# A change to a kernel

A Trainium2 kernel in raw Bass. Each change is traced through the code before it is run; then its result is given, and at the end why.

## The inputs

From the reference program:

~~~python
kernel_name = 'mk_gnn_resnorm_d4_gnn_r8_f6b61e'
~~~

The reference program's inputs, by name, type and shape:

~~~text
x: float32 [12500, 128]
src: int32 [200000]
dst: int32 [200000]
edge_type_200: int32 [200000]
L0_gnn_W: float32 [128, 128]
L1_gnn_W1r: float32 [128, 128]
L1_gnn_W1i: float32 [128, 128]
L1_gnn_b1r: float32 [128]
L1_gnn_b1i: float32 [128]
L1_gnn_t1r: float32 []
L1_gnn_t1i: float32 []
L1_gnn_eb1r: float32 [128]
L1_gnn_eb1i: float32 [128]
L1_gnn_W2r: float32 [128, 128]
L1_gnn_W2i: float32 [128, 128]
L1_gnn_b2r: float32 [128]
L1_gnn_b2i: float32 [128]
L1_gnn_t2r: float32 []
L1_gnn_t2i: float32 []
L1_gnn_eb2r: float32 [128]
L1_gnn_eb2i: float32 [128]
L2_gnn_emb_rel: float32 [200, 128]
L2_gnn_loop_weight: float32 [128, 128]
L2_gnn_attn_fc_w: float32 [128, 384]
L2_gnn_attn_fc2_w: float32 [1, 128]
L3_gnn_W1: float32 [128, 128]
L3_gnn_b1: float32 [128]
L3_gnn_W2: float32 [128, 128]
L3_gnn_b2: float32 [128]
~~~

## The kernel

This version passes the check below. Parts that the changes do not touch are left out, as marked.

~~~python
from contextlib import ExitStack
import numpy as np
import concourse.bass as bass
from concourse import mybir
F32 = mybir.dt.float32
BF16 = mybir.dt.bfloat16
I32 = mybir.dt.int32
U32 = mybir.dt.uint32
ALU = mybir.AluOpType
ACT = mybir.ActivationFunctionType
AX = mybir.AxisListType
P = 128
NODES, EDGES, D = 12500, 200000, 128
RELATIONS = 200
NODE_TILES = -(-NODES // P)
LAST_ROWS = NODES - (NODE_TILES - 1) * P
PADDED_NODES = NODE_TILES * P
EDGE_ROWS = -(-EDGES // P)
STEPS = EDGE_ROWS + NODE_TILES - 1
# ... lines 20 to 23 left out
DEG = 2 * EDGES // NODES
LANE = DEG * P
# ... lines 26 to 32 left out
PIECES = 3
AW = 136
A_DEN, A_NMAX, A_NORM, A_SDST = D, D + 1, D + 2, D + 2 + PIECES
GATHER_WORDS = 2048
GATHER_SLOTS = 14
STEP_SLOTS = 8
TILE_SLOTS = 8
FEW_SLOTS = 4
GATHER_LEAD = 4
T3W = 132
MASK = 2.0 ** 100
NO_MAX = 2.0 ** 80
EPS = 1e-5
ROOT = float(np.sqrt(np.float64(DEG)))
# ... lines 47 to 49 left out
N_LOADS = 3 + 9 + 3 + 5 + 2 + 2 + 4
TURN_BANKS = LANE // (4 * P)
# ... lines 52 to 57 stand in the diff
        self.sem, self.n = sem, 0
    def up(self):
        self.n += 1
        return 1
class Rings:
    def __init__(self, sems, passes):
        self.sems, self.slots, self.base = sems, {}, {}
        used = [0] * len(sems)
        for name, slots, gathers in passes:
            self.slots[name], self.base[name] = slots, list(used)
# ... lines 68 to 88 left out
def sort_table():
    table, buffer, done, turns, turned = [], 0, 0, 0, False
# ... lines 91 to 115 left out
    return table, buffer, done, turns
SORT, SORTED, SORT_DONE, SORT_TURNS = sort_table()
SORT_STAGES = len(SORT) + 1 + DEG // 4
# ... lines 119 to 122 left out
def program(nc, stack, a, out):
    def sb(name, shape, dt=F32):
# ... lines 125 to 133 stand in the diff
    edge_type = sb("edge_type", [P, STEP_COLS], BF16)
    tile_row = sb("tile_row", [1, STEP_COLS], I32)
    gather_ring = sb("gather_ring", [P, GATHER_WORDS])
    onehot = sb("onehot", [P, STEP_SLOTS, P])
    ident = sb("ident", [P, P])
# ... lines 139 to 141 left out
    iota_half = sb("iota_half", [P, P], BF16)
    norm_parts = sb("norm_parts", [P, NODE_TILES, 4], BF16)
    wide_few = sb("wide_few", [P, FEW_SLOTS, 2 * D])
    turned_few = sb("turned_few", [P, FEW_SLOTS, 2 * D])
    narrow_few = sb("narrow_few", [P, FEW_SLOTS, D])
    wide_many, turned_many, narrow_many = (
        keys[0][:, at * TILE_SLOTS * D:(at + n) * TILE_SLOTS * D].rearrange("p (s c) -> p s c", s=TILE_SLOTS)
        for at, n in ((0, 2), (2, 1), (3, 1)))
    small = sb("small", [P, TILE_SLOTS, 16])
# ... lines 151 to 158 left out
    b1 = sb("b1", [P, 2 * D])
    b2 = sb("b2", [P, 2 * D])
    eb1 = sb("eb1", [P, 2 * D])
# ... lines 162 to 165 left out
    inv_deg = sb("inv_deg", [P, NODE_TILES])
    norm_src = sb("norm_src", [P, NODE_TILES])
# ... lines 168 to 171 left out
    first_row = sb("first_row", [P, D])
    bank_all = [stack.enter_context(nc.psum_tensor(f"bank{i}", [P, 512], F32)) for i in range(8)]
# ... lines 174 to 180 stand in the diff
    def x_tile(t):
# ... lines 182 to 188 stand in the diff
    prep_products = sem("tensor_prep_products")
    prep_copies = sem("scalar_prep_copies")
    evolved = sem("scalar_evolution_steps")
    bounds_landed = sem("boundary_rows_landed")
    edges_landed = [sem(f"edge_rows_landed{i}") for i in range(2)]
# ... lines 194 to 200 stand in the diff
    step_summed = sem("step_summed")
    step_added = sem("step_added")
    sort_stepped = sem("sort_steps")
# ... lines 204 to 207 left out
    tile_a = sem("tile_first_product")
    tile_a_copied = sem("tile_first_copied")
    tile_b = sem("tile_second_product")
    tile_b_out = sem("tile_second_out")
    tile_c = sem("tile_third_product")
    tile_c_copied = sem("tile_third_copied")
    tile_d = sem("tile_fourth_product")
    tile_d_out = sem("tile_fourth_out")
    tile_end = sem("tile_vector_end")
    ln_in = sem("norm_input_made")
# ... lines 218 to 221 left out
    ln_out = sem("norm_result_made")
    row_stored = [sem(f"tile_row_stored{i}") for i in range(TILE_SLOTS)]
# ... lines 224 to 229 stand in the diff
    side_loaded = sem("side_src_loaded")
    parts_split = sem("norm_parts_split")
    score_steps = sem("score_split_steps")
# ... lines 233 to 252 left out
    def lap(stage, t):
        return stage * NODE_TILES + t + 1
# ... lines 255 to 314 left out
        for to, name in ((b1[:, 0:D], "L1_gnn_b1r"), (b1[:, D:], "L1_gnn_b1i"), (b2[:, 0:D], "L1_gnn_b2r"),
                         (b2[:, D:], "L1_gnn_b2i"), (eb1[:, 0:D], "L1_gnn_eb1r"), (eb1[:, D:], "L1_gnn_eb1i"),
                         (eb2[:, :], "L1_gnn_eb2r"), (l3b1[:, :], "L3_gnn_b1"), (l3b2[:, :], "L3_gnn_b2")):
# ... lines 318 to 339 left out
        e.iota(row_int, pattern=[[1, P]], base=0, channel_multiplier=0).then_inc(consts_made)
        e.iota(part_int, pattern=[[0, 1]], base=0, channel_multiplier=1).then_inc(consts_made)
        e.iota(j_part_int, pattern=[[P, STEP_GROUPS]], base=0, channel_multiplier=1).then_inc(consts_made)
        e.iota(s_int, pattern=[[1, STEP_COLS]], base=0, channel_multiplier=0).then_inc(consts_made)
# ... lines 344 to 432 left out
        A, B, Q, C, S, SA, CA, TMP, U, POS, NEG, K = range(12)
# ... lines 434 to 529 left out
        for source, rows, n in ((raw_w["L0_gnn_W"], P, 1), (raw_w["L1_gnn_W1r"], P, 1), (raw_w["L1_gnn_W1i"], P, 1),
                                (raw_w["L1_gnn_W2r"], P, 2), (raw_w["L1_gnn_W2i"], P, 2), (emb[0], P, 1),
                                (emb[1][0:REST, :], REST, 1)):
# ... lines 533 to 544 left out
        for rows, targets in ((P, ((w0T[:, :], 1.0),)), (P, ((w1T[:, 0:D], 1.0),)), (P, ((w1T[:, D:], 1.0),)),
                              (P, ((w2T_re[:, 0:D], 1.0), (w2T_im[:, D:], 1.0))),
                              (P, ((w2T_re[:, D:], 1.0), (w2T_im[:, 0:D], -1.0))),
                              (P, ((embT[:, 0:P], 1.0),)), (REST, ((embT[:, P:], 1.0),))):
# ... lines 549 to 568 left out
            e.wait_ge(prep_vector.sem, mark["rest", layer])
# ... lines 570 to 612 left out
    class Registers:
# ... lines 614 to 617 left out
        def parts(self, e, j, *columns):
# ... lines 619 to 621 left out
            scale, rows = (2, acc[:, :].bitcast(BF16)) if self.halves else (1, acc)
# ... lines 623 to 638 left out
    NBRS = SORT_DONE + 2
# ... lines 640 to 649 left out
                    e.wait_ge(prep_vector.sem, mark["keys"])
# ... lines 651 to 680 left out
    def sort_tensor(e):
# ... lines 682 to 695 left out
        for b in range(DEG // 4):
            e.wait_ge(sort_copied, TURN_BANKS * SORT_TURNS)
            e.wait_ge(sort_stepped, NBRS + max(0, b - 3))
            for i in range(4):
                e.transpose(tile_bank[b % 4][:, i * P:(i + 1) * P], by_slot[:, 4 * b + i, :],
                            ident[:, :]).then_inc(sort_turned)
            yield
    def sort_scalar(e):
        for what, b, _, buffer, done, turns, _ in SORT:
            if what == "turn":
                e.wait_ge(sort_stepped, done)
                e.wait_ge(sort_turned, 4 * (TURN_BANKS * turns + b + 1))
                e.activation(keys[1 - buffer][:, b * 4 * P:(b + 1) * 4 * P], tile_bank[b % 4][:, :],
                             ACT.Copy).then_inc(sort_copied)
# ... lines 710 to 715 stand in the diff
    def norm_aggr(e, stage, t, s):
        e.wait_ge(ln_stats, lap(stage, t))
        e.bn_aggr(small[:, s, 6:8], small[:, s, 0:6]).then_inc(ln_aggr)
    def norm_std(e, stage, t, s):
        e.wait_ge(ln_aggr, lap(stage, t))
        e.activation(small[:, s, 8:9], small[:, s, 7:8], ACT.Sqrt, bias=eps[:, :]).then_inc(ln_std)
    def norm_recip(e, stage, t, s):
        e.wait_ge(ln_std, lap(stage, t))
        e.reciprocal(small[:, s, 8:9], small[:, s, 8:9]).then_inc(ln_recip)
    def norm_out(e, stage, t, s, value, result):
        e.wait_ge(ln_recip, lap(stage, t))
        e.tensor_scalar(result, value, small[:, s, 6:7], small[:, s, 8:9], ALU.subtract, ALU.mult).then_inc(ln_out)
# ... lines 728 to 734 stand in the diff
            e.wait_ge(row_stored[s], stored(stage_tiles, t, slots))
# ... lines 736 to 738 left out
    def finish0_vector(e):
        degrees = acc[:, 0:NODE_TILES * AW].rearrange("p (t c) -> p t c", c=AW)[:, :, A_DEN]
# ... lines 741 to 743 left out
        e.reciprocal(inv_deg[:, :], norm_dst[:, :]).then_inc(deg_stepped)
# ... lines 745 to 747 left out
        for now in ends0():
# ... lines 749 to 762 left out
    def finish0_scalar(e):
        e.wait_ge(deg_stepped, 2)
        e.activation(norm_dst[:, :], norm_dst[:, :], ACT.Sqrt).then_inc(deg_rooted)
        for now in ends0():
# ... lines 767 to 772 left out
            if (t := due(now, 6, NODE_TILES, 2)) is not None:
                norm_std(e, 0, t, t % 8)
            if (t := due(now, 3, NODE_TILES, 2)) is not None:
                e.wait_ge(tile_b, t + 1)
                e.activation(narrow_many[:, t % 8, :], bank_all[t % 8][:, P:2 * P], ACT.Relu,
                             scale=inv_deg[:, t:t + 1]).then_inc(tile_b_out)
            if (t := due(now, 1, NODE_TILES, 2)) is not None:
                e.wait_ge(tile_a, t + 1)
                e.activation(turned_many[:, t % 8, 0:P], bank_all[t % 8][:, 0:P], ACT.Copy).then_inc(tile_a_copied)
# ... lines 782 to 787 stand in the diff
                e.matmul(bank_all[t % 8][:, 2 * P:], turned_many[:, t % 8, 0:P], w1T[:, :],
                         start=True, stop=True).then_inc(tile_d)
            if (t := due(now, 9, NODE_TILES, 2)) is not None:
                e.wait_ge(ln_out, lap(0, t))
                e.transpose(bank_all[t % 8][:, 0:P], x_tile(t), ident[:, :]).then_inc(tile_c)
            if (t := due(now, 2, NODE_TILES, 2)) is not None:
                e.wait_ge(tile_a_copied, t + 1)
                e.matmul(bank_all[t % 8][:, P:2 * P], turned_many[:, t % 8, 0:P], w0T[:, :],
                         start=True, stop=True).then_inc(tile_b)
# ... lines 797 to 804 left out
    def window_gpsimd(e, name, rows, width, lap_):
        slots = rings.slots[name]
        for i in range(NODE_TILES * DEG):
            t, k = divmod(i, DEG)
            if i >= slots:
                e.wait_ge(window_summed, lap_ * NODE_TILES * DEG + i - slots + 1)
            e.indirect_dma_start(ring_at(rings.slot(name, i), width, width), None, rows,
                                 bass.IndirectOffsetOnAxis(window_idx[:, k * NODE_TILES + t:k * NODE_TILES + t + 1], 0),
                                 bounds_check=rows.shape[0] - 1, oob_is_err=False).then_inc(
                rings.landed(name, i)[0], 16)
    def window_sum(e, name, width, i):
        t, k = divmod(i, DEG)
        e.wait_ge(*rings.landed(name, i))
        e.matmul(pass_bank[t % 2][:, 0:width], ident[:, :], ring_at(rings.slot(name, i), width, width),
                 start=(k == 0), stop=(k == DEG - 1)).then_inc(window_summed)
    def summed(lap_, t):
# ... lines 821 to 844 stand in the diff
            t, k = divmod(now, DEG)
            t -= 1
            if t < 0:
                yield
# ... lines 849 to 855 stand in the diff
                e.scalar_tensor_tensor(o, h, w[:, 0:1], eb1[:, :], ALU.mult, ALU.add).then_inc(mix_steps)
                e.wait_ge(mix_steps, steps + 1)
                e.scalar_tensor_tensor(o[:, re], h[:, im], w[:, 2:3], o[:, re], ALU.mult, ALU.add).then_inc(mix_steps)
                e.scalar_tensor_tensor(o[:, im], h[:, re], w[:, 1:2], o[:, im], ALU.mult, ALU.add).then_inc(mix_steps)
            if k == 2:
                e.wait_ge(window_summed, summed(0, t))
                e.wait_ge(mix_steps, steps + 3)
                e.scalar_tensor_tensor(o, sums[:, 0:2 * D], w[:, 3:4], o, ALU.mult, ALU.add).then_inc(mix_steps)
                e.wait_ge(mix_steps, steps + 4)
                e.scalar_tensor_tensor(o[:, re], sums[:, im], w[:, 5:6], o[:, re], ALU.mult, ALU.add).then_inc(mix_steps)
                e.scalar_tensor_tensor(o[:, im], sums[:, re], w[:, 4:5], o[:, im], ALU.mult, ALU.add).then_inc(mix_steps)
            if k == 6:
                e.wait_ge(tile_b, lap(1, t))
# ... lines 869 to 874 stand in the diff
                e.scalar_tensor_tensor(y, h[:, re], v[:, 3:4], y, ALU.mult, ALU.add).then_inc(ln_in)
                e.wait_ge(tile_d, lap(1, t))
# ... lines 877 to 882 stand in the diff
        e.wait_ge(tile_end, NODE_TILES)
        for now in range((NODE_TILES + 1) * DEG):
            t, k = divmod(now, DEG)
            if t < NODE_TILES:
                if k == 0 and t >= 2:
                    e.wait_ge(mix_steps, MIX * (t - 2) + 6)
                window_sum(e, "window1", 2 * D, now)
            t -= 1
            if t >= 0:
                s = t % 4
                bank, o = tile_bank[s], turned_few[:, s, :]
# ... lines 894 to 905 left out
        for now in range((NODE_TILES + 1) * DEG):
# ... lines 907 to 926 left out
    def hot_store(which, s):
        words = HIST_COLS * P // 2
        at = (2 * which + s) * words
# ... lines 930 to 992 left out
    def side_scalar(e):
# ... lines 994 to 996 left out
        e.activation(norm_src[:, :], norm_src[:, :], ACT.Sqrt).then_inc(side_rooted)
# ... lines 998 to 1000 left out
    def parts_vector(e):
        e.wait_ge(side_vector.sem, mark["side_end"])
        e.memset(norm_parts[:, :, :], 0.0).then_inc(parts_split)
# ... lines 1004 to 1104 stand in the diff
    edges_hot, nodes_hot = (keys[1][:, 3 * ring_words + i * ring_words // 2:][:, 0:ring_words // 2].bitcast(
        BF16).rearrange("p (s e) -> p s e", s=STEP_SLOTS) for i in range(2))
    ROW_COLS = T3W + 5
# ... lines 1108 to 1117 left out
        return bank_all[s][:, P:P + D + 1]
    def step_norms(s):
# ... lines 1120 to 1126 stand in the diff
            e.indirect_dma_start(ring_at(rings.slot("attention", j), ROW_COLS, T3W), None, attention_rows,
                                 bass.IndirectOffsetOnAxis(src_idx[:, j:j + 1], 0),
                                 bounds_check=PADDED_NODES - 1, oob_is_err=False).then_inc(
# ... lines 1130 to 1136 stand in the diff
                part, norms = late_regs.parts(e, j, (0, D + 1), (A_NORM, A_NORM + PIECES))
                e.wait_ge(a_summed, j + 1)
# ... lines 1139 to 1160 left out
            if (j := due(now, 4, STEPS, 2)) is not None:
                s = j % STEP_SLOTS
                l = step_small[:, s, 0:1]
                row = ring_at(rings.slot("attention", j), ROW_COLS, T3W)
# ... lines 1165 to 1176 left out
    def attention_tensor(e, regs):
        e.wait_ge(score_steps, ACC_READY)
        for now in steps_due():
            if (j := due(now, 14, STEPS, 2)) is not None:
                s = j % STEP_SLOTS
                row = ring_at(rings.slot("attention", j), ROW_COLS, T3W)
# ... lines 1183 to 1194 left out
            if (j := due(now, 3, STEPS, 2)) is not None:
                s = j % STEP_SLOTS
                parts = regs.parts(e, j, *((2 * A_SDST + i, 2 * A_SDST + i + 1) for i in range(PIECES)))
# ... lines 1198 to 1207 left out
        for now in steps_due():
# ... lines 1209 to 1232 left out
    def finish3_vector(e):
# ... lines 1234 to 1243 left out
        e.wait_ge(node_values, 3)
        e.scalar_tensor_tensor(conv_norm, conv_norm, 0.5 / MASK, norm_dst[:, :], ALU.mult, ALU.mult).then_inc(node_values)
# ... lines 1246 to 1251 stand in the diff
                if t == 0:
                    e.wait_ge(first_made, 3)
                e.wait_ge(ln_out, lap(2, t))
                e.scalar_tensor_tensor(v, first_row[:, :], conv_norm[:, t:t + 1], l3b1[:, :], ALU.mult,
                                       ALU.add).then_inc(tile_end)
            if (t := due(now, 6, NODE_TILES, 1)) is not None:
                norm_out(e, 2, t, t % 8, narrow_many[:, t % 8, :], x_tile(t))
# ... lines 1259 to 1262 left out
            if (t := due(now, 2, NODE_TILES, 1)) is not None:
                s = t % 8
                v, row = narrow_many[:, s, :], wide_many[:, s, 0:D]
# ... lines 1266 to 1272 stand in the diff
                    e.wait_ge(row_stored[t % 8], stored(STORES3, t - 8, 8))
                e.scalar_tensor_tensor(narrow_many[:, t % 8, :], acc_part(t, 0, D), inv_den[:, t:t + 1], x_tile(t),
                                       ALU.mult, ALU.add).then_inc(tile_d)
    own3 = [sem(f"attention_row_loaded{i}") for i in range(TILE_SLOTS)]
    def finish3_sync(e):
        e.wait_ge(node_values, 7)
        wait_stored(e, STORES2, 4)
        for t in range(NODE_TILES + 6):
            if t < NODE_TILES:
                if t >= 8:
                    e.wait_ge(row_stored[t % 8], stored(STORES3, t - 8, 8))
                e.dma_start(wide_many[:, t % 8, 0:D], attention_rows[tile_rows(t), 0:D]).then_inc(own3[t % 8], 16)
            if t >= 6:
                i = t - 6
                e.wait_ge(tile_d_out, lap(2, i))
                e.dma_start(conv_rows[tile_rows(i), :], narrow_many[:, i % 8, :]).then_inc(row_stored[i % 8], 16)
# ... lines 1289 to 1295 stand in the diff
        e.wait_ge(a_added, 2 * STEPS)
        e.transpose(bank_all[0][:, 0:P], x_tile(0), ident[:, :]).then_inc(first_turned)
        e.wait_ge(first_made, 2)
        e.matmul(bank_all[0][:, P:2 * P], turned_many[:, 0, 0:P], l3w1[:, :], start=True, stop=True).then_inc(first_turned)
    def finish3_scalar(e):
        for now in ends3(HOPS3):
            if (t := due(now, 8, NODE_TILES, 1)) is not None:
                v = narrow_many[:, t % 8, :]
                e.wait_ge(tile_end, lap(2, t))
# ... lines 1305 to 1315 left out
    def finish4_vector(e):
        e.wait_ge(step_added, 2 * STEPS)
        for now in ends3(HOPS4):
# ... lines 1319 to 1324 left out
            if (t := due(now, 4, NODE_TILES, 1)) is not None:
                s = t % 8
# ... lines 1327 to 1333 stand in the diff
                    e.wait_ge(row_stored[t], stored(STORES3, max(range(t, NODE_TILES, 8)), 8))
                else:
                    e.wait_ge(row_stored[t % 8], stored(STORES4, t - 8, 8))
                e.wait_ge(tile_b, lap(3, t))
                e.scalar_tensor_tensor(narrow_many[:, t % 8, :], bank_all[t % 8][:, P:2 * P], norm_dst[:, t:t + 1],
                                       l3b2[:, :], ALU.mult, ALU.add).then_inc(tile_end)
    def finish4_scalar(e):
        for now in ends3(HOPS4):
# ... lines 1342 to 1349 left out
        for now in ends3(HOPS4):
# ... lines 1351 to 1358 left out
    def finish4_sync(e):
        for t in range(NODE_TILES):
            n = P if t < NODE_TILES - 1 else LAST_ROWS
            e.wait_ge(ln_out, lap(3, t))
            e.dma_start(out[t * P:t * P + n, :], wide_many[0:n, t % 8, 0:D]).then_inc(row_stored[t % 8], 16)
        wait_stored(e, STORES4, 8)
    def vector(e):
        prep_vector_program(e)
        regs = Registers(e, "sum_tile")
        weave(sum_vector(e, "mean", 0, regs), sort_vector(e), STEPS, SORT_STAGES)
# ... lines 1369 to 1375 stand in the diff
        for _ in sum_vector(e, "conv", 1, regs):
            pass
        finish4_vector(e)
    def gpsimd(e):
# ... lines 1380 to 1382 left out
        e.wait_ge(step_added, STEPS)
# ... lines 1384 to 1391 stand in the diff
        e.wait_ge(ring_ones, 2 * GATHER_SLOTS)
        sum_gpsimd(e, "conv", conv_rows, 1)
    def tensor(e):
        prep_tensor_program(e)
        e.wait_ge(prep_vector.sem, mark["setup"])
# ... lines 1397 to 1402 stand in the diff
        for _ in sum_tensor(e, "conv", 1):
            pass
        finish4_tensor(e)
    def scalar(e):
# ... lines 1407 to 1410 left out
        weave(window1_scalar(e), side_scalar(e), NODE_TILES * DEG, SIDE_STEPS)
# ... lines 1412 to 1416 left out
        finish4_scalar(e)
# ... lines 1418 to 1423 stand in the diff
        finish3_sync(e)
# ... lines 1425 to 1436 left out
def kernel(**inputs):
# ... lines 1438 to 1442 left out
    rows = [np.concatenate([np.asarray(inputs[n]), np.full((fill,), v, np.int32)]).reshape(EDGE_ROWS, P)
# ... lines 1444 to 1452 left out
~~~

## The check

Each version is built for the chip and then run in the instruction-level simulator with its race detector on. The run must end, and the outputs must be finite and agree with the reference within bounds. A version can fail by a data race, a semaphore race, a deadlock, NaN or inf, wrong values, a read of memory that it has not written, or a refusal by the build. The simulator fills memory that was never written with NaN and refuses most reads of bytes that still belong to an earlier tile.

## Change 1, to the kernel above

~~~diff
--- before.py
+++ after.py
@@ -52,6 +52,13 @@
 HIST_COLS = 8
 HALF_LOAD = LOAD_COLS // 2
 HIST_GROUPS = HALF_LOAD // HIST_COLS
+ACC_WORDS = (NODE_TILES + 1) * AW
+SPLIT_COLS = 3 * D
+SPLIT_WORDS = NODE_TILES * SPLIT_COLS // 2
+COUNT_WORDS = PADDED_NODES // 2
+GROUPS = LANE // P
+GROUP_COLS = 4 * NODE_TILES
+HOT_GROUPS = 4
 SIDE_STEPS = LOAD_COLS // HIST_COLS + RELATIONS + 10
 class Tally:
     def __init__(self, sem):
@@ -125,9 +132,10 @@
         return stack.enter_context(nc.sbuf_tensor(name, shape, dt))
     def sem(name):
         return stack.enter_context(nc.semaphore(name))
-    x_all = sb("x_all", [P, NODE_TILES * D])
-    acc = sb("acc", [P, (NODE_TILES + 1) * AW])
-    keys = [sb("keys0", [P, LANE]), sb("keys1", [P, LANE])]
+    arena = sb("arena", [P, ACC_WORDS + NODE_TILES * D])
+    acc, x_all = arena[:, 0:ACC_WORDS], arena[:, ACC_WORDS:]
+    keys_all = sb("keys", [P, 2 * LANE])
+    keys = [keys_all[:, 0:LANE], keys_all[:, LANE:]]
     window_idx = sb("window_idx", [P, DEG * NODE_TILES], U32)
     src_idx = sb("src_idx", [P, STEP_COLS], U32)
     dst_local = sb("dst_local", [P, STEP_COLS])
@@ -174,7 +182,9 @@
     pass_bank, tile_bank = bank_all[0:4], bank_all[4:8]
     def table(name, width):
         return nc.dram_tensor(name, (PADDED_NODES, width), F32, kind="Internal").ap()
-    hidden1, hidden2 = table("hidden1", 2 * D), table("hidden2", D)
+    hidden1 = table("hidden1", 2 * D)
+    own_rows, loop_rows = table("own_rows", D), table("loop_rows", D)
+    nbr_rows = nc.dram_tensor("nbr_rows", (P, LANE), F32, kind="Internal").ap()
     attention_rows, conv_rows = table("attention_rows", T3W), table("conv_rows", D)
     def tile_rows(t, n=P):
         return slice(t * P, t * P + n)
@@ -182,7 +192,25 @@
         return x_all[:, t * D:(t + 1) * D]
     def acc_part(t, lo, hi):
         return acc[:, t * AW + lo:t * AW + hi]
-    acc_spare = acc[:, NODE_TILES * AW:NODE_TILES * AW + NODE_TILES]
+    split = arena[:, ACC_WORDS + NODE_TILES * D - SPLIT_WORDS:].bitcast(BF16).rearrange(
+        "p (t c) -> p t c", c=SPLIT_COLS)
+    counts = [a_[:, at:at + COUNT_WORDS].bitcast(BF16).rearrange("p (h w) -> p h w", w=P)
+              for a_, at in ((arena, 0), (keys_all, 2 * LANE - COUNT_WORDS))]
+    nbr_back = arena[:, 0:LANE]
+    entries = window_idx[:, :].bitcast(I32)
+    high_iota = b1[:, 0:GROUP_COLS // 2].bitcast(BF16)
+    high_iota_int = arena[:, LANE:LANE + GROUP_COLS].bitcast(I32)
+    quad_int = arena[:, LANE + GROUP_COLS:LANE + GROUP_COLS + 1].bitcast(I32)
+    quad_base = small[:, TILE_SLOTS - 1, 0:1]
+    digits = small[:, 4:6, :].rearrange("p s c -> p (s c)").bitcast(I32)
+    high_code = [eb1[:, i * GROUPS:(i + 1) * GROUPS] for i in range(2)]
+    low_code = [eb1[:, D + i * GROUPS // 2:D + (i + 1) * GROUPS // 2].bitcast(BF16) for i in range(2)]
+    low_hot = [onehot[:, 4 + 2 * i:6 + 2 * i, :].rearrange("p s e -> p (s e)").bitcast(BF16).rearrange(
+        "p (g e) -> p g e", e=P) for i in range(2)]
+    high_hot = [gather_ring[:, i * HOT_GROUPS * GROUP_COLS // 2:(i + 1) * HOT_GROUPS * GROUP_COLS // 2].bitcast(
+        BF16).rearrange("p (g e) -> p g e", e=GROUP_COLS) for i in range(2)]
+    own_few = onehot[:, 0:FEW_SLOTS, :]
+    score_all = inv_deg
     loaded = sem("inputs_loaded")
     consts_made = sem("pool_constants_made")
     prep_vector = Tally(sem("vector_prep_steps"))
@@ -194,7 +222,7 @@
     x_loaded = sem("x_loaded")
     gathered = [sem(f"gather_landed{i}") for i in range(GATHER_SLOTS)]
     rings = Rings(gathered, (("mean", GATHER_SLOTS, STEPS), ("window1", GATHER_WORDS // (2 * D), NODE_TILES * DEG),
-                             ("window2", GATHER_SLOTS, NODE_TILES * DEG), ("attention", GATHER_SLOTS, STEPS),
+                             ("attention", GATHER_SLOTS, STEPS),
                              ("conv", GATHER_SLOTS, STEPS)))
     ring_ones = sem("ring_ones_set")
     hot_made = sem("onehot_made")
@@ -224,6 +252,23 @@
     own_loaded = [sem(f"tile_row_loaded{i}") for i in range(FEW_SLOTS)]
     window_summed = sem("window_summed")
     mix_steps = sem("layer_mix_steps")
+    split_steps = sem("hidden2_split_steps")
+    own_saved = [sem(f"own_row_saved{i}") for i in range(FEW_SLOTS)]
+    own_back = [sem(f"own_row_back{i}") for i in range(FEW_SLOTS)]
+    loop_stored = [sem(f"loop_row_stored{i}") for i in range(FEW_SLOTS)]
+    nbrs_saved = sem("neighbours_saved")
+    nbrs_loaded = sem("neighbours_loaded")
+    codes_set = sem("pool_code_iotas")
+    codes_made = sem("vector_code_iotas")
+    nbrs_turned = sem("neighbours_turned")
+    nbrs_copied = sem("neighbours_copied")
+    digit_steps = sem("tile_digit_steps")
+    lows_made = sem("low_onehots_made")
+    highs_made = sem("high_onehots_made")
+    built = sem("count_groups_built")
+    counted = sem("count_groups_copied")
+    dense_done = sem("dense_tile_summed")
+    dense_added = sem("dense_tile_added")
     side_vector = Tally(sem("side_vector_steps"))
     side_counted = sem("side_degree_products")
     side_rooted = sem("side_degree_rooted")
@@ -710,6 +755,9 @@
             yield
         for _ in range(1 + DEG // 4):
             yield
+    def sort_sync(e):
+        e.wait_ge(sort_stepped, NBRS)
+        e.dma_start(nbr_rows[:, :], keys[1 - SORTED][:, :]).then_inc(nbrs_saved, 16)
     def norm_stats(e, stage, t, s, value):
         e.wait_ge(ln_in, lap(stage, t))
         e.bn_stats(small[:, s, 0:6], value).then_inc(ln_stats)
@@ -728,7 +776,7 @@
     def stored(stage_tiles, t, slots):
         before = sum(len(range(t % slots, NODE_TILES, n)) if t % slots < n else 0 for n in stage_tiles)
         return 16 * (before + t // slots + 1)
-    STORES0, STORES1, STORES2, STORES3, STORES4 = (), (8,), (8, 4), (8, 4, 4), (8, 4, 4, 8)
+    STORES0, STORES2, STORES3, STORES4 = (), (8,), (8, 4), (8, 4, 8)
     def wait_stored(e, stage_tiles, slots):
         for s in range(slots):
             t = max(range(s, NODE_TILES, slots))
@@ -782,6 +830,7 @@
     def finish0_tensor(e):
         e.wait_ge(step_added, STEPS)
         e.wait_ge(sort_stepped, SORT_END)
+        e.wait_ge(nbrs_saved, 16)
         for now in ends0():
             if (t := due(now, 11, NODE_TILES, 2)) is not None:
                 e.wait_ge(tile_c_copied, t + 1)
@@ -821,24 +870,24 @@
         return (lap_ * NODE_TILES + t + 1) * DEG
     re, im = slice(0, D), slice(D, 2 * D)
     MIX = 7
+    PIECE_STEPS = 5
     def window1_sync(e):
         wait_stored(e, STORES0, 8)
         for t in range(NODE_TILES):
             if t >= 4:
-                e.wait_ge(row_stored[t % 4], stored(STORES1, t - 4, 4))
-                e.wait_ge(tile_end, lap(1, t - 4))
+                e.wait_ge(split_steps, PIECE_STEPS * (t - 3))
             else:
                 e.wait_ge(deg_stepped, 3)
             e.dma_start(wide_few[:, t % 4, :], hidden1[tile_rows(t), :]).then_inc(own_loaded[t % 4], 16)
             if t == 0:
                 e.dma_start(side_raw, src_wide).then_inc(side_loaded, 16)
+                e.dma_start(nbr_back, nbr_rows[:, :]).then_inc(nbrs_loaded, 16)
             if t >= 1:
                 window1_store(e, t - 1)
         window1_store(e, NODE_TILES - 1)
     def window1_store(e, t):
-        e.wait_ge(mix_steps, MIX * (t + 1))
-        e.wait_ge(ln_in, lap(1, t))
-        e.dma_start(hidden2[tile_rows(t), :], narrow_few[:, t % 4, :]).then_inc(row_stored[t % 4], 16)
+        e.wait_ge(tile_end, lap(1, t))
+        e.dma_start(own_rows[tile_rows(t), :], own_few[:, t % 4, :]).then_inc(own_saved[t % 4], 16)
     def window1_vector(e):
         w, v = evo[0], evo[1]
         for now in range((NODE_TILES + 1) * DEG):
@@ -849,7 +898,7 @@
                 continue
             s = t % 4
             sums, bank, h, o = pass_bank[t % 2], tile_bank[s], wide_few[:, s, :], turned_few[:, s, :]
-            y, own = narrow_few[:, s, :], acc_part(t, 0, D)
+            y, own = narrow_few[:, s, :], own_few[:, s, :]
             steps = MIX * t
             if k == 1:
                 e.wait_ge(own_loaded[s], 16 * (t // 4 + 1))
@@ -869,6 +918,8 @@
                 e.tensor_tensor(h, bank[:, 2 * D:], b2[:, :], ALU.add).then_inc(tile_c_copied)
             if k == 8:
                 e.wait_ge(tile_b_out, lap(1, t))
+                if t >= 4:
+                    e.wait_ge(own_saved[s], 16 * (t // 4))
                 e.scalar_tensor_tensor(own, h[:, re], v[:, 0:1], x_tile(t), ALU.mult, ALU.add).then_inc(tile_d)
                 e.tensor_scalar(y, h[:, im], v[:, 5:6], None, ALU.mult).then_inc(mix_steps)
                 e.wait_ge(mix_steps, steps + 7)
@@ -877,6 +928,22 @@
                 e.scalar_tensor_tensor(own, h[:, im], v[:, 2:3], own, ALU.mult, ALU.add).then_inc(tile_c)
                 e.wait_ge(tile_c, lap(1, t))
                 e.tensor_tensor(own, own, eb2[:, :], ALU.add).then_inc(tile_end)
+            if k == 10:
+                e.wait_ge(ln_in, lap(1, t))
+                e.wait_ge(tile_end, lap(1, t))
+                e.tensor_copy(split[:, t, 0:D], y).then_inc(split_steps)
+            if k == 12:
+                e.wait_ge(split_steps, PIECE_STEPS * t + 1)
+                e.tensor_tensor(h[:, re], y, split[:, t, 0:D], ALU.subtract).then_inc(split_steps)
+            if k == 14:
+                e.wait_ge(split_steps, PIECE_STEPS * t + 2)
+                e.tensor_copy(split[:, t, D:2 * D], h[:, re]).then_inc(split_steps)
+            if k == 16:
+                e.wait_ge(split_steps, PIECE_STEPS * t + 3)
+                e.tensor_tensor(h[:, im], h[:, re], split[:, t, D:2 * D], ALU.subtract).then_inc(split_steps)
+            if k == 18:
+                e.wait_ge(split_steps, PIECE_STEPS * t + 4)
+                e.tensor_copy(split[:, t, 2 * D:], h[:, im]).then_inc(split_steps)
             yield
     def window1_tensor(e):
         e.wait_ge(deg_stepped, 3)
@@ -1004,101 +1071,225 @@
         e.wait_ge(parts_split, 1)
         e.tensor_copy(norm_parts[:, :, 0], norm_src[:, :]).then_inc(parts_split)
         e.wait_ge(parts_split, 2)
-        e.tensor_tensor(acc_spare, norm_src[:, :], norm_parts[:, :, 0], ALU.subtract).then_inc(parts_split)
+        e.tensor_tensor(inv_deg[:, :], norm_src[:, :], norm_parts[:, :, 0], ALU.subtract).then_inc(parts_split)
         e.wait_ge(parts_split, 3)
-        e.tensor_copy(norm_parts[:, :, 1], acc_spare).then_inc(parts_split)
+        e.tensor_copy(norm_parts[:, :, 1], inv_deg[:, :]).then_inc(parts_split)
         e.wait_ge(parts_split, 4)
-        e.tensor_tensor(acc_spare, acc_spare, norm_parts[:, :, 1], ALU.subtract).then_inc(parts_split)
+        e.tensor_tensor(inv_deg[:, :], inv_deg[:, :], norm_parts[:, :, 1], ALU.subtract).then_inc(parts_split)
         e.wait_ge(parts_split, 5)
-        e.tensor_copy(norm_parts[:, :, 2], acc_spare).then_inc(parts_split)
+        e.tensor_copy(norm_parts[:, :, 2], inv_deg[:, :]).then_inc(parts_split)
     PARTS = 6
-    SPLIT = 7
+    DENSE_LEAD = GROUPS + 2
+    HOT_AHEAD = DENSE_LEAD + HOT_GROUPS + 1
+    DIGITS = 4
+    ADDS = 3
+    WINDOW_GROUPS = NODE_TILES * GROUPS
+    count_bank = [pass_bank[2], pass_bank[3], tile_bank[0], tile_bank[1]]
+    end_bank = [tile_bank[2], tile_bank[3]]
+    turned_bank = [tile_bank[b % 4] for b in range(GROUPS // 4)]
+    def codes_gpsimd(e):
+        e.wait_ge(nbrs_loaded, 16)
+        e.iota(high_iota_int, pattern=[[1, GROUP_COLS]], base=-GROUP_COLS // 2, channel_multiplier=0).then_inc(codes_set)
+        e.iota(quad_int, pattern=[[0, 1]], base=0, channel_multiplier=1).then_inc(codes_set)
+    def codes_vector(e):
+        e.wait_ge(tile_end, lap(1, NODE_TILES - 1))
+        e.wait_ge(split_steps, PIECE_STEPS * NODE_TILES)
+        e.wait_ge(codes_set, 2)
+        e.tensor_copy(high_iota, high_iota_int).then_inc(codes_made)
+        e.tensor_scalar(quad_int, quad_int, 5, None, ALU.logical_shift_right).then_inc(codes_made)
+        e.wait_ge(codes_made, 2)
+        e.tensor_scalar(quad_base, quad_int, float(NODE_TILES), -float(GROUP_COLS // 2), ALU.mult,
+                        ALU.add).then_inc(codes_made)
+        to = entries.rearrange("p (t g) -> p g t", g=GROUPS)
+        e.wait_ge(window_summed, summed(0, NODE_TILES - 1))
+        for b in range(GROUPS // 4):
+            e.wait_ge(nbrs_turned, b + 1)
+            e.tensor_copy(to[:, 4 * b:4 * b + 4, :], turned_bank[b][:, :].rearrange(
+                "p (g t) -> p g t", g=4)[:, :, 0:NODE_TILES]).then_inc(nbrs_copied)
+        e.wait_ge(codes_made, 3)
+        e.wait_ge(nbrs_copied, GROUPS // 4)
+    def codes_tensor(e):
+        e.wait_ge(tile_end, lap(1, NODE_TILES - 1))
+        e.wait_ge(nbrs_loaded, 16)
+        for b in range(GROUPS // 4):
+            if b >= 4:
+                e.wait_ge(nbrs_copied, b - 3)
+            for i in range(3):
+                e.transpose(turned_bank[b][:, i * P:(i + 1) * P], nbr_back[:, (4 * b + i) * P:(4 * b + i + 1) * P],
+                            ident[:, :])
+            e.transpose(turned_bank[b][:, 3 * P:], nbr_back[:, (4 * b + 3) * P:(4 * b + 4) * P],
+                        ident[:, :]).then_inc(nbrs_turned)
+    def hot_vector(e, b):
+        t, g = divmod(b, GROUPS)
+        c, i = divmod(b, HOT_GROUPS)
+        if g == 0:
+            here = entries[:, t * GROUPS:(t + 1) * GROUPS]
+            if t >= 2:
+                e.wait_ge(highs_made, (t - 1) * GROUPS)
+                e.wait_ge(lows_made, (t - 1) * GROUPS // HOT_GROUPS)
+            e.tensor_scalar(digits, here, P - 1, None, ALU.bitwise_and).then_inc(digit_steps)
+            e.wait_ge(digit_steps, DIGITS * t + 1)
+            e.tensor_copy(low_code[t % 2], digits).then_inc(digit_steps)
+            e.wait_ge(digit_steps, DIGITS * t + 2)
+            e.tensor_scalar(digits, here, 7, None, ALU.logical_shift_right).then_inc(digit_steps)
+            e.wait_ge(digit_steps, DIGITS * t + 3)
+            e.tensor_scalar(high_code[t % 2], digits, quad_base, None, ALU.add).then_inc(digit_steps)
+            e.wait_ge(digit_steps, DIGITS * t + 4)
+        if i == 0:
+            if c >= 2:
+                e.wait_ge(built, HOT_GROUPS * (c - 1))
+            e.tensor_tensor(
+                low_hot[c % 2],
+                low_code[t % 2][:, g:g + HOT_GROUPS].rearrange("p (c o) -> p c o", o=1).to_broadcast([P, HOT_GROUPS, P]),
+                iota_half[:, :].rearrange("p (o w) -> p o w", o=1).to_broadcast([P, HOT_GROUPS, P]),
+                ALU.is_equal).then_inc(lows_made)
+        e.tensor_scalar(high_hot[c % 2][:, i, :], high_iota, high_code[t % 2][:, g:g + 1], None,
+                        ALU.is_equal).then_inc(highs_made)
     def window2_vector(e):
-        for now in range((NODE_TILES + 1) * DEG):
-            t, k = divmod(now, DEG)
+        for now in range(-HOT_AHEAD, (NODE_TILES + 1) * GROUPS):
+            if now + HOT_AHEAD < WINDOW_GROUPS:
+                hot_vector(e, now + HOT_AHEAD)
+            t, k = divmod(now, GROUPS)
             t -= 1
             if t < 0:
                 continue
             s = t % 4
-            sums, bank = pass_bank[t % 2], tile_bank[s]
+            sums, bank = pass_bank[t % 2], end_bank[t % 2]
             v, row = narrow_few[:, s, :], wide_few[:, s, :]
-            if k == 0:
-                e.wait_ge(window_summed, summed(1, t))
+            if k == 1:
+                e.wait_ge(dense_done, t + 1)
+                e.wait_ge(own_back[s], 16 * (t // 4 + 1))
                 if t >= 4:
                     e.wait_ge(row_stored[s], stored(STORES2, t - 4, 4))
                 else:
-                    e.wait_ge(tile_end, lap(1, NODE_TILES - 1))
-                    wait_stored(e, STORES1, 4)
+                    wait_stored(e, STORES0, 8)
                     e.wait_ge(parts_split, PARTS)
-                e.tensor_tensor(v, sums[:, 0:D], acc_part(t, 0, D), ALU.add).then_inc(ln_in)
-                e.wait_ge(ln_in, lap(2, t))
+                e.tensor_tensor(v, sums[:, 0:D], own_few[:, s, :], ALU.add).then_inc(dense_added)
+            if k == 2:
+                e.wait_ge(dense_added, ADDS * t + 1)
+                e.tensor_tensor(v, sums[:, D:2 * D], v, ALU.add).then_inc(dense_added)
+            if k == 3:
+                e.wait_ge(dense_added, ADDS * t + 2)
+                e.tensor_tensor(v, sums[:, 2 * D:3 * D], v, ALU.add).then_inc(dense_added)
+            if k == 4:
+                e.wait_ge(dense_added, ADDS * t + 3)
                 e.bn_stats(small[:, s, 0:6], v).then_inc(ln_stats)
-            if k == 1:
+            if k == 5:
                 norm_aggr(e, 1, t, s)
-            if k == 3:
+            if k == 7:
                 norm_recip(e, 1, t, s)
-            if k == 4:
+            if k == 8:
                 norm_out(e, 1, t, s, v, row[:, 0:D])
-            if k == 8:
+            if k == 14:
                 e.wait_ge(tile_b, lap(2, t))
+                if t >= 4:
+                    e.wait_ge(loop_stored[s], 16 * (t // 4))
                 e.memset(row[:, D:D + 1], 1.0).then_inc(tile_c)
                 e.tensor_copy(row[:, D + 1:D + 2], bank[:, P + D:P + D + 1]).then_inc(tile_c_copied)
                 e.tensor_copy(row[:, D + 2:T3W].bitcast(BF16), norm_parts[:, t, :]).then_inc(tile_d)
-                e.tensor_tensor(x_tile(t), row[:, 0:D], bank[:, P:P + D], ALU.add).then_inc(mix_steps)
-                steps = SPLIT * t
-                e.memset(acc_part(t, 0, AW), 0.0).then_inc(score_steps)
-                e.wait_ge(score_steps, steps + 1)
-                e.memset(acc_part(t, A_NMAX, A_NMAX + 1), NO_MAX).then_inc(score_steps)
-                score, rest = small[:, s, 9:10], small[:, s, 10:11]
-                parts = acc_part(t, A_SDST, A_SDST + 2).bitcast(BF16)
-                e.tensor_copy(score, bank[:, P + D + 1:P + D + 2]).then_inc(tile_d_out)
-                e.wait_ge(tile_d_out, lap(1, t))
-                e.wait_ge(score_steps, steps + 2)
-                e.tensor_copy(parts[:, 0:1], score).then_inc(score_steps)
-                e.wait_ge(score_steps, steps + 3)
-                e.tensor_tensor(rest, score, parts[:, 0:1], ALU.subtract).then_inc(score_steps)
-                e.wait_ge(score_steps, steps + 4)
-                e.tensor_copy(parts[:, 1:2], rest).then_inc(score_steps)
-                e.wait_ge(score_steps, steps + 5)
-                e.tensor_tensor(rest, rest, parts[:, 1:2], ALU.subtract).then_inc(score_steps)
-                e.wait_ge(score_steps, steps + 6)
-                e.tensor_copy(parts[:, 2:3], rest).then_inc(score_steps)
-        e.memset(acc_part(NODE_TILES, 0, AW), 0.0).then_inc(score_steps)
-    ACC_READY = SPLIT * NODE_TILES + 1
+                e.tensor_tensor(turned_few[:, s, P:], row[:, 0:D], bank[:, P:P + D], ALU.add).then_inc(mix_steps)
+                e.tensor_copy(score_all[:, t:t + 1], bank[:, P + D + 1:P + D + 2]).then_inc(tile_d_out)
     def window2_scalar(e):
-        for t in range(NODE_TILES):
-            s = t % 4
-            norm_std(e, 1, t, s)
-            e.wait_ge(tile_a, lap(2, t))
-            e.activation(turned_few[:, s, 0:P], tile_bank[s][:, 0:P], ACT.Copy).then_inc(tile_a_copied)
+        for now in range(-DENSE_LEAD, (NODE_TILES + 1) * GROUPS):
+            b = now + DENSE_LEAD - 1
+            if 0 <= b < WINDOW_GROUPS:
+                t, g = divmod(b, GROUPS)
+                if g == 0 and t >= 2:
+                    e.wait_ge(dense_done, t - 1)
+                if b == 0:
+                    e.wait_ge(nbrs_turned, GROUPS // 4)
+                e.wait_ge(built, b + 1)
+                e.activation(counts[t % 2].rearrange("p h w -> p w h")[:, 4 * g:4 * g + 4, :],
+                             count_bank[b % 4][:, 0:GROUP_COLS].rearrange("p (q h) -> p q h", q=4),
+                             ACT.Copy).then_inc(counted)
+            t, k = divmod(now, GROUPS)
+            t -= 1
+            if t >= 0:
+                if k == 6:
+                    norm_std(e, 1, t, t % 4)
+                if k == 11:
+                    e.wait_ge(tile_a, lap(2, t))
+                    e.activation(turned_few[:, t % 4, 0:P], end_bank[t % 2][:, 0:P], ACT.Copy).then_inc(tile_a_copied)
     def window2_tensor(e):
-        e.wait_ge(tile_end, lap(1, NODE_TILES - 1))
+        e.wait_ge(nbrs_copied, GROUPS // 4)
         e.wait_ge(side_vector.sem, mark["side_end"])
-        for now in range((NODE_TILES + 1) * DEG):
-            t, k = divmod(now, DEG)
-            if t < NODE_TILES:
-                if k == 0 and t >= 2:
-                    e.wait_ge(ln_in, lap(2, t - 2))
-                window_sum(e, "window2", D, now)
+        e.wait_ge(split_steps, PIECE_STEPS * NODE_TILES)
+        for now in range(-DENSE_LEAD, (NODE_TILES + 1) * GROUPS):
+            b = now + DENSE_LEAD
+            if b < WINDOW_GROUPS:
+                c, i = divmod(b, HOT_GROUPS)
+                if b >= 4:
+                    e.wait_ge(counted, b - 3)
+                e.wait_ge(lows_made, c + 1)
+                e.wait_ge(highs_made, b + 1)
+                e.matmul(count_bank[b % 4][:, 0:GROUP_COLS], low_hot[c % 2][:, i, :], high_hot[c % 2][:, i, :],
+                         start=True, stop=True).then_inc(built)
+            t, k = divmod(now, GROUPS)
+            if 0 <= t < NODE_TILES:
+                if k == 0:
+                    e.wait_ge(counted, (t + 1) * GROUPS)
+                    if t >= 2:
+                        e.wait_ge(dense_added, ADDS * (t - 1))
+                for h in range(k * NODE_TILES // GROUPS, (k + 1) * NODE_TILES // GROUPS):
+                    m = e.matmul(pass_bank[t % 2][:, 0:SPLIT_COLS], counts[t % 2][:, h, :], split[:, h, :],
+                                 start=(h == 0), stop=(h == NODE_TILES - 1))
+                    if h == NODE_TILES - 1:
+                        m.then_inc(dense_done)
             t -= 1
             if t >= 0:
                 s = t % 4
-                bank = tile_bank[s]
-                if k == 5:
+                bank = end_bank[t % 2]
+                if k == 10:
                     e.wait_ge(ln_out, lap(1, t))
-                    if t >= 4:
-                        e.wait_ge(score_steps, SPLIT * (t - 3))
+                    if t >= 2:
+                        e.wait_ge(tile_d_out, lap(1, t - 2))
+                        e.wait_ge(mix_steps, MIX * NODE_TILES + t - 1)
                     e.transpose(bank[:, 0:P], wide_few[:, s, 0:D], ident[:, :]).then_inc(tile_a)
-                if k == 7:
+                if k == 12:
                     e.wait_ge(tile_a_copied, lap(2, t))
                     e.matmul(bank[:, P:P + D + 2], turned_few[:, s, 0:P], loop_w[:, :],
                              start=True, stop=True).then_inc(tile_b)
     def window2_sync(e):
-        for t in range(NODE_TILES):
-            e.wait_ge(tile_c, lap(2, t))
-            e.wait_ge(tile_c_copied, lap(2, t))
-            e.wait_ge(tile_d, lap(2, t))
-            e.dma_start(attention_rows[tile_rows(t), :], wide_few[:, t % 4, 0:T3W]).then_inc(row_stored[t % 4], 16)
+        for t in range(-2, NODE_TILES):
+            i = t + 2
+            if i < NODE_TILES:
+                if i >= 4:
+                    e.wait_ge(dense_added, ADDS * (i - 4) + 1)
+                else:
+                    for s in range(FEW_SLOTS):
+                        e.wait_ge(own_saved[s], 16 * len(range(s, NODE_TILES, FEW_SLOTS)))
+                e.dma_start(own_few[:, i % 4, :], own_rows[tile_rows(i), :]).then_inc(own_back[i % 4], 16)
+            if t >= 0:
+                e.wait_ge(tile_c, lap(2, t))
+                e.wait_ge(tile_c_copied, lap(2, t))
+                e.wait_ge(tile_d, lap(2, t))
+                e.dma_start(attention_rows[tile_rows(t), :], wide_few[:, t % 4, 0:T3W]).then_inc(row_stored[t % 4], 16)
+                e.wait_ge(mix_steps, MIX * NODE_TILES + t + 1)
+                e.dma_start(loop_rows[tile_rows(t), :], turned_few[:, t % 4, P:]).then_inc(loop_stored[t % 4], 16)
+        e.wait_ge(dense_done, NODE_TILES)
+        for s in range(FEW_SLOTS):
+            e.wait_ge(loop_stored[s], 16 * len(range(s, NODE_TILES, FEW_SLOTS)))
+        e.dma_start(x_all.rearrange("p (t d) -> p t d", d=D),
+                    loop_rows.rearrange("(t p) d -> p t d", p=P)).then_inc(x_loaded, 16)
+    def sums_vector(e):
+        rows = acc.rearrange("p (t c) -> p t c", c=AW)[:, 0:NODE_TILES, :]
+        parts = acc.bitcast(BF16).rearrange("p (t c) -> p t c", c=2 * AW)[:, 0:NODE_TILES,
+                                                                          2 * A_SDST:2 * A_SDST + PIECES]
+        e.wait_ge(dense_done, NODE_TILES)
+        e.wait_ge(tile_d_out, lap(1, NODE_TILES - 1))
+        e.memset(acc, 0.0).then_inc(score_steps)
+        e.wait_ge(score_steps, 1)
+        e.memset(rows[:, :, A_NMAX:A_NMAX + 1], NO_MAX).then_inc(score_steps)
+        e.tensor_copy(parts[:, :, 0], score_all[:, :]).then_inc(score_steps)
+        e.wait_ge(score_steps, 3)
+        e.tensor_tensor(score_all[:, :], score_all[:, :], parts[:, :, 0], ALU.subtract).then_inc(score_steps)
+        e.wait_ge(score_steps, 4)
+        e.tensor_copy(parts[:, :, 1], score_all[:, :]).then_inc(score_steps)
+        e.wait_ge(score_steps, 5)
+        e.tensor_tensor(score_all[:, :], score_all[:, :], parts[:, :, 1], ALU.subtract).then_inc(score_steps)
+        e.wait_ge(score_steps, 6)
+        e.tensor_copy(parts[:, :, 2], score_all[:, :]).then_inc(score_steps)
+    ACC_READY = 7
     ring_words = STEP_SLOTS * P
     logit, weightT, weight = (keys[1][:, i * ring_words:(i + 1) * ring_words].rearrange(
         "p (s e) -> p s e", s=STEP_SLOTS) for i in range(3))
@@ -1120,7 +1311,7 @@
         return bank_all[s][:, P + D + 1:P + D + 1 + PIECES]
     def attention_gpsimd(e):
         wait_stored(e, STORES2, 4)
-        e.wait_ge(window_summed, summed(1, NODE_TILES - 1))
+        e.wait_ge(dense_done, NODE_TILES)
         for j in range(STEPS):
             if j >= GATHER_SLOTS:
                 e.wait_ge(a_summed, j - GATHER_SLOTS + 1)
@@ -1130,7 +1321,6 @@
                 rings.landed("attention", j)[0], 16)
     def attention_vector(e, regs, late_regs):
         e.wait_ge(score_steps, ACC_READY)
-        e.wait_ge(tile_b, lap(2, NODE_TILES - 1))
         for now in steps_due():
             if (j := due(now, 15, STEPS, 2)) is not None:
                 s = j % STEP_SLOTS
@@ -1246,6 +1436,7 @@
         e.wait_ge(node_values, 5)
         e.tensor_tensor(inv_den, inv_den, some_in, ALU.mult).then_inc(node_values)
         e.wait_ge(node_values, 7)
+        e.wait_ge(x_loaded, 48)
         for now in ends3(HOPS3):
             if (t := due(now, 7, NODE_TILES, 1)) is not None:
                 v = narrow_many[:, t % 8, :]
@@ -1266,7 +1457,7 @@
                 e.wait_ge(own3[s], 16 * (t // 8 + 1))
                 e.wait_ge(tile_d, lap(3, t))
                 e.scalar_tensor_tensor(v, row, alone[:, t:t + 1], v, ALU.mult, ALU.add).then_inc(ln_in)
-                e.wait_ge(ln_in, lap(3, t))
+                e.wait_ge(ln_in, lap(2, t))
                 e.bn_stats(small[:, s, 0:6], v).then_inc(ln_stats)
             if (t := due(now, 1, NODE_TILES, 1)) is not None:
                 if t >= 8:
@@ -1289,7 +1480,7 @@
     def finish3_gpsimd(e):
         e.wait_ge(a_kept, STEPS)
         for t in range(NODE_TILES):
-            e.wait_ge(ln_in, lap(3, t))
+            e.wait_ge(ln_in, lap(2, t))
             e.memset(acc_part(t, 0, A_DEN + 1), 0.0).then_inc(acc_cleared)
     def finish3_tensor(e):
         e.wait_ge(ln_out, lap(2, 0))
@@ -1327,7 +1518,7 @@
                 v = narrow_many[:, s, :]
                 e.wait_ge(tile_end, lap(3, t))
                 e.scalar_tensor_tensor(v, v, 0.0, x_tile(t), ALU.max, ALU.add).then_inc(ln_in)
-                e.wait_ge(ln_in, lap(4, t))
+                e.wait_ge(ln_in, lap(3, t))
                 e.bn_stats(small[:, s, 0:6], v).then_inc(ln_stats)
             if (t := due(now, 3, NODE_TILES, 1)) is not None:
                 if t < 8:
@@ -1369,7 +1560,9 @@
         finish0_vector(e)
         weave(window1_vector(e), side_vector_program(e), NODE_TILES * DEG, SIDE_STEPS)
         parts_vector(e)
+        codes_vector(e)
         window2_vector(e)
+        sums_vector(e)
         attention_vector(e, regs, Registers(e, "late_tile"))
         finish3_vector(e)
         e.wait_ge(acc_cleared, NODE_TILES)
@@ -1384,8 +1577,7 @@
         e.wait_ge(sort_stepped, SORT_END)
         wait_stored(e, STORES0, 8)
         window_gpsimd(e, "window1", hidden1, 2 * D, 0)
-        wait_stored(e, STORES1, 4)
-        window_gpsimd(e, "window2", hidden2, D, 1)
+        codes_gpsimd(e)
         attention_gpsimd(e)
         finish3_gpsimd(e)
         wait_stored(e, STORES3, 8)
@@ -1397,6 +1589,7 @@
         weave(sum_tensor(e, "mean", 0), sort_tensor(e), STEPS, SORT_STAGES)
         finish0_tensor(e)
         weave(window1_tensor(e), side_tensor(e), NODE_TILES * DEG, SIDE_STEPS)
+        codes_tensor(e)
         window2_tensor(e)
         attention_tensor(e, Registers(e, "dst_tile", True))
         finish3_tensor(e)
@@ -1418,6 +1611,7 @@
     def sync(e):
         load_program(e)
         x_program(e)
+        sort_sync(e)
         finish0_sync(e)
         window1_sync(e)
         window2_sync(e)
~~~

### Trace

1. Hunks in order.
   - Constants.
   - `acc` and `x_all` become views of `arena`, and both `keys` become views of `keys_all`.
   - `hidden2` is dropped for `own_rows`, `loop_rows` and `nbr_rows`.
   - New aliases sit in arena, keys, `window_idx`, `b1`, `eb1`, `small`, `onehot`, `gather_ring` and `inv_deg`.
   - The rings lose "window2", and new semaphores are added.
   - `sort_sync` saves the neighbours. `STORES*` is shortened. `finish0_tensor` waits on `nbrs_saved`.
   - window1 splits `y` into three bf16 pieces and stores `own`. `parts_vector` uses `inv_deg`.
   - `codes_*`, `hot_vector` and the new window2 build count matrices and multiply them by `split`.
   - `sums_vector` initialises acc in bulk. `ln_in` laps drop by one. Callers are rewired.

2. Arena sizes. NODE_TILES=98, so ACC_WORDS=99·136=13464, x is 12544 and the total is 26008, the same bytes as before. SPLIT_WORDS=98·192=18816, so `split` starts at word 7192. `counts[0]` is 0..6272, `nbr_back` 0..4096, and the iotas 4096..4489. `counts[1]` is `keys_all` 1920..8192. None of the simultaneously live views overlap.

3. Does `split[:, t, :]` destroy an x tile still to be read? Its end is 7192+192(t+1), and x_tile(t+1) starts at 13464+128(t+1). That needs 64(t+1) ≤ 6272, so t+1 ≤ 98, which holds with equality at t=97. Tile t's own x is read at k=8 and the chain to `tile_end` is awaited at k=10. Closed exactly.

4. Are keys saved before reuse? The store waits on `sort_stepped, NBRS`, the count at which `sort_tensor` starts reading. finish0's products wait on `nbrs_saved, 16`, and the copies into the keys views follow those products. The lines that build the sorted buffer are left out. The reload into acc words follows `wait_stored(e, STORES0, 8)`, so finish0 has finished with acc.

5. window1 slots. Load t waits on `split_steps` 5(t-3): t=4 gives 5, t=97 gives 470, each being tile t-4's full count. `own` for t=4 waits on `own_saved[0]` ≥ 16. Each split instruction waits for its predecessor (5t+1 through 5t+4), and k=10 waits on both `ln_in` and `tile_end`, which covers the reads of `h` before `h[:, re]` is overwritten. The Trainium skill warns that same-engine read-after-write needs a semaphore; these have one.

6. Code preparation. `entries` is overwritten after `window_summed` reaches 98·32=3136, so every gather has used its index. Transpose b≥4 waits on `nbrs_copied` b-3, which frees bank b%4. `to[:, 4b:4b+4, :]` and its source are both [128,4,98]. quad = partition>>5, and `quad_base` = 98q-196.

7. Do the one-hots mean the right thing? Group g holds lane entries 128g+e, with destination w=(128g+e)//32=4g+e//32. The high code is h+98q-196 and the iota runs -196..195, exact in bf16. Output column q·98+h is copied to `counts[:, h, 4g+q]`. The dense product contracts the low digit with `split[:, h, :]` and accumulates h=0..97. Widths 392 and 384 fit the 512 fp32 of one bank. The three bf16 pieces keep nearly all of fp32, so no value fault shows. Padded rows enter with zero counts.

8. Hot buffers. `low_hot` takes 256 words per half in onehot slots 4..7; `high_hot` takes 1568 of 2048 ring words. Chunk c≥2 waits on `built` 4(c-1), meaning chunk c-2 is consumed. Codes for tile t≥2 wait on highs 32(t-1) and lows 8(t-1). `digits` is reused only after `digit_steps` 4t has been seen.

9. Can the leads deadlock?
   - The vector queue makes group now+39, tensor builds now+34, scalar copies now+33.
   - At vector now=4c-39, `built` ≥ 4c-4 needs tensor step 4c-39, whose highs were made five steps earlier.
   - Tensor needs `counted` b-3, scalar step now-3.
   - Scalar at b=32t needs `dense_done` t-1, finished at tensor step 32t-33. That step's build needs only groups through 32t-3.
   - Dense t at step 32t needs `counted` 32(t+1), scalar step 32t-2, and `dense_added` 3(t-1), made at vector step 32(t-1)+3.
   - The row chain runs 5,6,7,8,10,11,12,14. No cycle appears.

10. Banks. Counts use pass 2, 3 and tile 0, 1; ends use tile 2, 3; dense uses pass 0, 1. Tensor waits on `nbrs_copied` 8, `side_end` and all `split_steps`, so earlier readers are gone. The `end_bank` transpose waits on `tile_d_out` and `mix_steps` of t-2. The copy incrementing `tile_c_copied` precedes both on the Vector queue, which the Trainium skill's TensorE page calls strict FIFO. Dense t≥2 waits for all three adds.

11. Sync. Load i=0 waits for all `own_saved`, so the DRAM rows exist. Load i≥4 waits on `dense_added` 3(i-4)+1, the only read of that slot. `turned_few[:, s, P:]` waits on `loop_stored` 16·(t//4). The final x load waits on `dense_done` 98 and all loop stores, and finish3 waits on `x_loaded, 48`. The loads making the first 32 are in `x_program`, left out; a full-tile load and a remainder load (LAST_ROWS=84) would fit.

12. `sums_vector`. memset gives 1, the next two give 3, then 4, 5, 6, 7 = ACC_READY. It waits on `dense_done` 98 before clearing acc over `counts[0]` and `split`. Attention tensor and vector wait for 7, and tile 97's bank reads precede `tile_d_out`. Pool gathers into the ring only after `dense_done` 98.

13. Counters. `ln_in` is now incremented in finish0, window1, finish3 and finish4, giving laps 2 and 3 as changed. `row_stored` stages are 8, 4, 8, 8; STORES2=(8,), STORES3=(8,4) and STORES4=(8,4,8) match. The `tile_*` laps keep one increment per stage. About 26 semaphores are added against the 256 on the core, of which some are reserved; the old total is not fully printed, but the visible lists lie below.

14. Weighing: the riskiest access is `split` growing over unread x tiles, closed by the exact inequality in step 3 and the k=10 waits. Next is the clearing of acc, closed by `e.wait_ge(dense_done, NODE_TILES)`. The remaining doubt is in unprinted lines: the `x_loaded` base, the sorted lane layout, and what the side program occupies. The forecast is a pass.

Verdict before the run: it passes the check (chance of passing: 85 in 100).

### Result

The version passed the check. It also gave the right result on a Trainium2 chip.

## Why change 1 passed

A near version failed with a data race:

~~~text
RaceCondition: Single-core race (core 0)
READ(window_idx) without proper synchronization with prior op WRITE(window_idx) which is DVE instruction #5558, but this READ is only synchronized with DVE instructions through #5557.
Prior Instruction I-22884 : DVE TensorCopy wait:S[neighbours_turned]>=5 out=[dt.int32@window_idx_set+16:[[3136, 128], [1, 4], [32, 98]]] in=[dt.float32@bank4_set:[[512, 128], [128, 4], [1, 98]]]  update:S[neighbours_copied]++1
[cut]
~~~

From that version to this one:

~~~diff
--- before.py
+++ after.py
@@ -1108,4 +1108,5 @@
                 "p (g t) -> p g t", g=4)[:, :, 0:NODE_TILES]).then_inc(nbrs_copied)
         e.wait_ge(codes_made, 3)
+        e.wait_ge(nbrs_copied, GROUPS // 4)
     def codes_tensor(e):
         e.wait_ge(tile_end, lap(1, NODE_TILES - 1))
~~~

The riskiest spot is the handover of `window_idx` inside the Vector queue. `codes_vector` fills `entries`, an int32 view of `window_idx`, with eight `tensor_copy` instructions (GROUPS = 32, so `GROUPS // 4` = 8). `hot_vector` then reads `entries[:, t * GROUPS:(t + 1) * GROUPS]` on the same engine. Tile 0's slice takes words from all eight copies. The closing `e.wait_ge(nbrs_copied, GROUPS // 4)` in `codes_vector` orders them.

The near version lacks that line. Its message names the write that waits on `neighbours_turned` >= 5 and lands at `window_idx_set+16`, which is copy b = 4, DVE #5558. The read is synchronised only through #5557. That boundary follows from the code: the last transpose group, b = 7, waits on `nbrs_copied` 4, so Vector's wait for `nbrs_turned` 8 proves copies 0 to 3 only. Copies 4 to 7 stay open. The reader is not named; likely it is the first `tensor_scalar(digits, here, P - 1, ...)`. Tensor's own `e.wait_ge(nbrs_copied, GROUPS // 4)` comes too late to help it.

The deciding rule is that Vector queue order does not make a same-engine read-after-write safe. The message applies it, and the Trainium skill's VectorE page states it from measurements on trn2.

The trace in hindsight. The forecast was right. Step 3 (`split` against unread x tiles) and the lead arithmetic of step 9 carry most of the pass, and both recount correctly. The gap is in steps 6 and 8. Step 6 checks the bank reuse and shapes of the eight copies, and step 8 the reuse of codes and digits, but neither asks what orders those copies before the first read of `entries` on Vector. Step 10 cites the count of 8 only for Tensor, although step 5 had applied the same-engine rule to the split chain. Steps 4, 11 and 14 lean on left-out lines: the sort buffer, the `x_loaded` base and the side program. The pass settles those doubts for this check, and the chip run gave the right result.

To carry over. When a change makes Vector write a buffer in several instructions and read it back on Vector, look for a wait on the last write's own semaphore. Waits routed through another engine may prove only the earlier writes, here copies 0 to 3 of 8.
